# A change to a kernel

A Trainium2 kernel in raw Bass. Each change is traced through the code before it is run; then its result is given, and at the end why.

## The inputs

From the reference program:

~~~python
kernel_name = 'mk_adaln_d1_jaxref_r8_b1b5b4'
~~~

The reference program's inputs, by name, type and shape:

~~~text
L0_attn_x: float32 [4, 1024, 128]
L0_attn_ln_gamma: float32 [128]
L0_attn_ln_beta: float32 [128]
L0_attn_W_in: float32 [512, 128]
L0_attn_conv_w: float32 [256, 1, 4]
L0_attn_conv_b: float32 [256]
L0_attn_W_out: float32 [128, 256]
L0_attn_A: float32 [16, 16]
L0_attn_Bm: float32 [16, 256]
L0_attn_Cm: float32 [16, 256]
L0_ffn_router_w1: float32 [128, 128]
L0_ffn_router_w2: float32 [128, 16]
L0_ffn_w1: float32 [16, 128, 256]
L0_ffn_w2: float32 [16, 128, 256]
L0_ffn_w3: float32 [16, 256, 128]
L0_c: float32 [4, 128]
L0_wmod: float32 [128, 768]
~~~

## The kernel

This version passes the check below. Parts that the changes do not touch are left out, as marked.

~~~python
from contextlib import ExitStack
import concourse.bass as bass
from concourse import mybir
# ... lines 4 to 9 stand in the diff
STEPS = 8
LN_EPS = 1e-5
CAPACITY = 32
CONV_TAPS = 4
LOWEST = -3.4028234e38
class Order:
    def __init__(self, eng, sem):
        self.eng, self.sem, self.at = eng, sem, 0
    def after(self, ins):
        self.at += 1
        ins.then_inc(self.sem, 1)
        self.eng.wait_ge(self.sem, self.at)
def adaln_block(nc, x, vectors, w_mod, w_in_t, w_in_x, w_out_t, a_pair, c_m, b_m_t, router_w1,
                router_w2, w1, w2, w3, out):
    B, L, D = x.shape
    CH = L // STEPS
    INNER = w_in_t.shape[1] // 2
    M = INNER // P
    S = a_pair.shape[0]
    E, _, DFF = w1.shape
    FH = DFF // P
    G = 4
    NG = E // G
    HALF = STEPS // 2
    W = HALF * CH
    UNITS = 2 * B
    SLOTS = 8
    PAD = (STEPS - 1) * S
# ... lines 38 to 43 left out
    with ExitStack() as ctx:
        def sb(name, shape, dt=F32):
            return ctx.enter_context(nc.sbuf_tensor(name, shape, dt))
        def sem(name):
            return ctx.enter_context(nc.semaphore(name))
        bank = [ctx.enter_context(nc.psum_tensor(f"bank{i}", [P, W], F32)) for i in range(8)]
        ident = sb("ident", [P, P])
        ones = sb("ones", [P, P])
        minus_half = sb("minus_half", [P, STEPS])
        batch_row = sb("batch_row", [P, NG, B])
        select_last = sb("select_last", [S, P])
# ... lines 55 to 60 left out
        win_x = sb("win_x", [P, M, D])
        wout_t = sb("wout_t", [P, M, D])
        apair = sb("apair", [S, 2, S])
# ... lines 64 to 70 stand in the diff
        scale_a = sb("scale_a", [P, B, D])
        gates = sb("gates", [P, B, 2 * D])
        mod_b = sb("mod_b", [P, 2, B])
        wout_g = sb("wout_g", [P, B, M, D])
        powers = sb("powers", [S, 3, (STEPS + 1) * S])
        plain = sb("plain", [S, 3, 4, S])
        bin_w = sb("bin_w", [S, D])
        into_pad = sb("into_pad", [P, PAD + P])
        last_pad = sb("last_pad", [P, 2, PAD + P])
# ... lines 80 to 85 left out
        xs = sb("xs", [P, B, STEPS, D])
        hs = sb("hs", [P, B, STEPS, D])
        xhat = sb("xhat", [P, STEPS, D])
        xn = sb("xn", [P, STEPS, D])
        xn_t = sb("xn_t", [P, 2, STEPS, CH])
        u = sb("u", [P, M, STEPS, CH + 1])
        conv = sb("conv", [P, M, B, STEPS * CH])
# ... lines 93 to 100 left out
        xhat3 = sb("xhat3", [P, 2, HALF, D])
        h2_t = sb("h2_t", [P, 2, W])
        routed = xs
# ... lines 104 to 120 stand in the diff
        den = sb("den", [P, 1])
        rden = sb("rden", [P, 1])
        w_top = sb("w_top", [P, CAPACITY])
        slot_at = sb("slot_at", [P, 2, NG * B])
        slot_row = sb("slot_row", [P, NG * B], U32)
# ... lines 126 to 136 left out
        onehot, _ = over(conv, 0, BF16, NG, B, STEPS * CH)
# ... lines 138 to 143 left out
        parts, at = over(gate_z, at, BF16, NG, 3, B, D)
        in_x = [sem(f"in_x{b}") for b in range(B)]
        in_vec, in_wmod, in_win, in_winx, in_wout, in_a, in_bm = (
            sem(n) for n in ("in_vec", "in_wmod", "in_win", "in_winx", "in_wout", "in_a", "in_bm"))
        in_c, in_r1, in_r2 = sem("in_c"), sem("in_r1"), sem("in_r2")
        in_expert = [sem(f"in_expert{i}") for i in range(SLOTS)]
        const_ready = sem("const_ready")
        pool_order, dve_order, act_order = sem("pool_order"), sem("dve_order"), sem("act_order")
# ... lines 152 to 155 left out
        mod_ready = sem("mod_ready")
        gates_ready = sem("gates_ready")
        wout_ready = sem("wout_ready")
        pow_mm, pow_ready = sem("pow_mm"), sem("pow_ready")
        var_ready, rstd_ready = sem("var_ready"), sem("rstd_ready")
        xhat_ready, h_ready, xn_ready = sem("xhat_ready"), sem("h_ready"), sem("xn_ready")
        base_ready = sem("base_ready")
        tr_done, xnt_ready = sem("tr_done"), sem("xnt_ready")
        xz_mm, u_ready, xz_read = sem("xz_mm"), sem("u_ready"), sem("xz_read")
        scan_in = sem("scan_in")
        conv_done, silu_done = sem("conv_done"), sem("silu_done")
# ... lines 167 to 169 left out
        out_mm, x1_ready = sem("out_mm"), sem("x1_ready")
        xhat3_ready, stored = sem("xhat3_ready"), [sem("stored0"), sem("stored1")]
# ... lines 172 to 177 stand in the diff
        picked_in = [sem(f"picked_in{g}") for g in range(NG)]
# ... lines 179 to 181 left out
        hi_ready, mid_ready, lo_ready, rest_ready = (
            sem("hi_ready"), sem("mid_ready"), sem("lo_ready"), sem("rest_ready"))
        onehot_ready = sem("onehot_ready")
        scatter_mm, final_ready = sem("scatter_mm"), sem("final_ready")
        out_stored = sem("out_stored")
        tr_bank = bank[0:2]
# ... lines 188 to 196 stand in the diff
            sp.dma_start(vec[:, :], vectors).then_inc(in_vec, 16)
            sp.dma_start(xs[:, 0], x_rows[0]).then_inc(in_x[0], 16)
            sp.dma_start(wmod[:, :], w_mod).then_inc(in_wmod, 16)
            sp.dma_start(apair[:, :, :], a_pair).then_inc(in_a, 16)
# ... lines 201 to 204 left out
            for b in range(2, B):
                sp.dma_start(xs[:, b], x_rows[b]).then_inc(in_x[b], 16)
            sp.dma_start(wout_t[:, :, :], w_out_t).then_inc(in_wout, 16)
            sp.dma_start(r1[:, :], router_w1).then_inc(in_r1, 16)
# ... lines 209 to 215 stand in the diff
                sp.dma_start(experts[:, s, DFF:2 * DFF], w2[e]).then_inc(in_expert[s], 16)
                sp.dma_start(experts[:, s, 2 * DFF:].rearrange("p (f d) -> p f d", f=FH), w3[e]).then_inc(
# ... lines 218 to 237 left out
        def _(pool):
            order = Order(pool, pool_order)
            order.after(pool.memset(ident[:, :], 0.0))
            pool.affine_select(out=ident[:, :], in_=ident[:, :], compare_op=ALU.not_equal, fill=1.0, base=0,
                               pattern=[[-1, P]], channel_multiplier=1).then_inc(const_ready, 1)
            pool.memset(minus_half[:, :], -0.5).then_inc(const_ready, 1)
            def power(kind, b, j0, n, count):
# ... lines 245 to 285 stand in the diff
            pool.wait_ge(stored[0], 16 * B)
            pool.wait_ge(stored[1], 16 * B)
            for t in range(NG * B):
# ... lines 289 to 292 left out
            for g in range(NG):
                pool.wait_ge(hi_ready, g + 1)
                pool.tensor_tensor(rest, value, parts[:, g, 0], ALU.subtract).then_inc(rest_ready, 1)
                pool.wait_ge(mid_ready, g + 1)
# ... lines 297 to 304 stand in the diff
                act.activation(shift_a[:, b, :], xz_bank[b][:, 0:D], ACT.Copy).then_inc(mod_ready, 1)
            act.wait_ge(mod_mm, B + 1)
# ... lines 307 to 319 stand in the diff
                        act.wait_ge(xz_mm, 8 * (b - 1))
                    act.activation(xn_t[:, b % 2, hf * HALF:(hf + 1) * HALF, :], tr_bank[hf][:, :],
                                   ACT.Identity, scale=gamma, bias=beta).then_inc(xnt_ready, 1)
                n = 8 * b
                for hf in range(2):
# ... lines 325 to 332 stand in the diff
                        act.activation(conv[:, m, b, hf * W:(hf + 1) * W], src[:, :], ACT.Identity,
                                       scale=conv_w[:, CONV_TAPS * m + 3:CONV_TAPS * m + 4],
                                       bias=conv_b[:, m:m + 1]).then_inc(xz_read, 1)
                for hf in range(2):
                    for m in range(M):
                        n += 1
# ... lines 339 to 350 stand in the diff
                act.activation(h2_t[:, hf, :], tr3_bank[:, :], ACT.Identity, scale=mod_b[:, 1, b:b + 1],
                               bias=mod_b[:, 0, b:b + 1]).then_inc(h2_ready, 1)
                act.wait_ge(router_mm, k + 1)
                act.wait_ge(base_ready, B)
# ... lines 355 to 371 stand in the diff
                    act.wait_ge(ffn_mm, G * (g - 1))
# ... lines 373 to 377 left out
            def part(g, i):
                if i == 0:
                    act.wait_ge(value_ready, g + 1)
                    act.activation(parts[:, g, 0], value, ACT.Copy).then_inc(hi_ready, 1)
                elif i == 1:
                    act.wait_ge(rest_ready, 2 * g + 1)
                    act.activation(parts[:, g, 1], rest, ACT.Copy).then_inc(mid_ready, 1)
                else:
                    act.wait_ge(rest_ready, 2 * g + 2)
                    act.activation(parts[:, g, 2], rest, ACT.Copy).then_inc(lo_ready, 1)
            chosen_norm(0)
            for e in range(E):
                g, q = e // G, e % G
                act.wait_ge(ffn_mm, e + 1)
                if e >= 2:
# ... lines 393 to 402 stand in the diff
        def _(pe):
# ... lines 404 to 408 left out
                          stop=True).then_inc(mod_mm, 1)
# ... lines 410 to 439 stand in the diff
                    pe.wait_ge(xn_ready, 2 * b + hf + 1)
# ... lines 441 to 447 left out
                for part in range(2):
                    for hf in range(2):
                        pe.wait_ge(xnt_ready, 2 * b + hf + 1)
                        for m in range(M):
# ... lines 452 to 456 left out
                            pe.matmul(xz_bank[n % 4][:, :], win_t[:, part * INNER + m * P:part * INNER + (m + 1) * P],
                                      xn_t[:, b % 2, hf * HALF:(hf + 1) * HALF, :], start=True, stop=True
                                      ).then_inc(xz_mm, 1)
# ... lines 460 to 470 stand in the diff
                ins = pe.matmul(small_bank[:, 0:B * 16], last_pad[:, 0, PAD - S * i:PAD - S * i + P],
# ... lines 472 to 507 left out
            for n in range(UNITS + 2):
                if n < UNITS:
# ... lines 510 to 514 left out
                    for m in range(M):
                        for k in range(HALF):
                            ins = pe.matmul(sc_bank[m][:, k * CH:(k + 1) * CH],
# ... lines 518 to 531 stand in the diff
                    pe.wait_ge(y_ready, 2 * (k1 + 1))
# ... lines 533 to 535 left out
                    for k in range(HALF):
                        for m in range(M):
                            ins = pe.matmul(out_bank[:, k * D:(k + 1) * D], y[:, k1 % 2, m, k * P:(k + 1) * P],
                                            wout_g[:, b, m, :], start=(m == 0), stop=(m == M - 1))
# ... lines 540 to 565 stand in the diff
                    pe.wait_ge(pickt_ready, g)
                for b in range(B):
                    ins = pe.transpose(ptr_bank[:, b * P:(b + 1) * P], picked[:, g, b, :], ident[:, :])
# ... lines 569 to 583 left out
            for e in range(E):
# ... lines 585 to 594 left out
                                        stop=True)
# ... lines 596 to 617 stand in the diff
            order = Order(dve, dve_order)
            dve.memset(ones[:, :], 1.0).then_inc(ones_ready, 1)
            def ln_stats(kind, src, stats, b, j0, n):
# ... lines 621 to 625 left out
                total, gap, m2, gap2 = (tmp[:, k, 0:n] for k in range(4))
# ... lines 627 to 642 stand in the diff
            def conv_taps(b, m):
                if m == 0:
                    dve.wait_ge(xz_read, 8 * b + 4)
                acc = conv[:, m, b].rearrange("p (j c) -> p j c", c=CH)
                for s in range(1, CONV_TAPS):
                    w = conv_w[:, CONV_TAPS * m + 3 - s:CONV_TAPS * m + 4 - s]
                    dve.scalar_tensor_tensor(out=acc[:, s:, :], in0=u[:, m, 0:STEPS - s, 1:], scalar=w,
                                             in1=acc[:, s:, :], op0=ALU.mult, op1=ALU.add)
                    ins = dve.scalar_tensor_tensor(out=acc[:, 0:s, :], in0=u[:, m, STEPS - s:, 0:CH], scalar=w,
                                                   in1=acc[:, 0:s, :], op0=ALU.mult, op1=ALU.add)
# ... lines 653 to 664 stand in the diff
                if b > 0:
                    dve.wait_ge(gates_ready, b)
                order.after(dve.tensor_scalar(gate_sign, raw, 0.0, 2.0, ALU.is_ge, ALU.mult))
                order.after(dve.scalar_tensor_tensor(out=gate_size, in0=gate_sign, scalar=-1.0, in1=raw,
                                                     op0=ALU.add, op1=ALU.mult))
# ... lines 670 to 719 stand in the diff
                    ins = dve.scalar_tensor_tensor(out=wout_g[:, b, m, :], in0=wout_t[:, m, :], scalar=0.5,
                                                   in1=gates[:, b, 0:D], op0=ALU.mult, op1=ALU.mult)
# ... lines 722 to 742 left out
            dve.tensor_tensor(y1[:, :, :].rearrange("p b C -> p (b C)"), y1[:, :, :].rearrange("p b C -> p (b C)"),
# ... lines 744 to 750 stand in the diff
                    dve.wait_ge(silu_done, 2 * (b + 1))
                    if n >= 2:
                        dve.wait_ge(out_mm, n - 1)
                    for m in range(M):
                        dve.wait_ge(sc_mm, 2 * n + m + 1)
                        dve.tensor_tensor(conv[:, m, b, cols], conv[:, m, b, cols], sc_bank[m][:, :],
                                          ALU.add).then_inc(sc_read, 1)
                        dve.wait_ge(sc_read, 2 * n + m + 1)
# ... lines 759 to 773 stand in the diff
                    dve.wait_ge(out_mm, k1 + 1)
                    dve.wait_ge(base_ready, b + 1)
                    rows = hs[:, b, hf * HALF:(hf + 1) * HALF, :].rearrange("p j d -> p (j d)")
# ... lines 777 to 811 stand in the diff
            def one_hot(t):
                dve.tensor_scalar(onehot[:, t // B, t % B, :], token_of[:, :, :].rearrange("p j c -> p (j c)"),
                                  slot_at[:, 0, t:t + 1], None, ALU.is_equal).then_inc(onehot_ready, 1)
            def expert_value(g):
# ... lines 816 to 818 left out
                for b in range(B):
                    ins = dve.scalar_tensor_tensor(out=value[:, b, :], in0=eout_bank[:, b * D:(b + 1) * D],
# ... lines 821 to 871 left out
~~~

## The check

Each version is built for the chip and then run in the instruction-level simulator with its race detector on. The run must end, and the outputs must be finite and agree with the reference within bounds. A version can fail by a data race, a semaphore race, a deadlock, NaN or inf, wrong values, a read of memory that it has not written, or a refusal by the build. The simulator fills memory that was never written with NaN and refuses most reads of bytes that still belong to an earlier tile.

## Change 1, to the kernel above

~~~diff
--- before.py
+++ after.py
@@ -4,6 +4,7 @@
 F32 = mybir.dt.float32
 BF16 = mybir.dt.bfloat16
 U32 = mybir.dt.uint32
+I32 = mybir.dt.int32
 ALU = mybir.AluOpType
 ACT = mybir.ActivationFunctionType
 P = 128
@@ -64,7 +65,10 @@
         bm_t = sb("bm_t", [P, M, S])
         c_block = sb("c_block", [P, STEPS, INNER])
         r1 = sb("r1", [P, P])
-        r2 = sb("r2", [P, 32])
+        r2 = sb("r2", [P, 2, 2 * E])
+        next_half = sb("next_half", [P, P])
+        lane = sb("lane", [P, 1], I32)
+        half_start = sb("half_start", [P, 1])
         experts = sb("experts", [P, SLOTS, 2 * DFF + FH * D])
         cond_s = sb("cond_s", [P, B])
         shift_a = sb("shift_a", [P, B, D])
@@ -104,17 +108,24 @@
         st1 = sb("st1", [P, STEPS, 6])
         st2 = sb("st2", [P, STEPS, 6])
         tmp = sb("tmp", [P, 4, STEPS])
-        mean = sb("mean", [P, 3, B, STEPS])
+        neg_mean = sb("neg_mean", [P, 3, B, STEPS])
+        neg_shift = sb("neg_shift", [P, 3, B, STEPS])
         var = sb("var", [P, 3, B, STEPS])
         rstd = sb("rstd", [P, 3, B, STEPS])
-        logits = sb("logits", [P, CH, STEPS])
-        left = xn[:, :, :].rearrange("p j d -> p (j d)")
-        exps = xhat[:, :, :].rearrange("p j d -> p (j d)")
-        top = sb("top", [P, CAPACITY])
-        top_at = sb("top_at", [P, CAPACITY], U32)
-        top_at_f = sb("top_at_f", [P, CAPACITY])
-        neg_max = sb("neg_max", [P, 1])
-        exp_all = sb("exp_all", [P, 1])
+        CH2 = CH // 2
+        logits = sb("logits", [P, CH2, STEPS])
+        left = xn[:, 0:HALF, :].rearrange("p j d -> p (j d)")
+        exps = xhat[:, 0:HALF, :].rearrange("p j d -> p (j d)")
+        found = sb("found", [P, 2 * CAPACITY])
+        found_at = sb("found_at", [P, CAPACITY], U32)
+        neg_max = sb("neg_max", [P, 2])
+        half_max = sb("half_max", [P, 2])
+        half_sum = sb("half_sum", [P, 2])
+        half_part = sb("half_part", [P, 2])
+        best = sb("best", [P, CAPACITY])
+        best_token = sb("best_token", [P, CAPACITY])
+        keep = sb("keep", [P, CAPACITY])
+        exp_all = sb("exp_all", [P, 2])
         exp_top = sb("exp_top", [P, 1])
         e_top = sb("e_top", [P, CAPACITY])
         rz = sb("rz", [P, 1])
@@ -172,6 +183,7 @@
         tr3_done, h2_ready, router_mm, routed_ready = (
             sem("tr3_done"), sem("h2_ready"), sem("router_mm"), sem("routed_ready"))
         logits_mm, logits_ready = sem("logits_mm"), sem("logits_ready")
+        found_ready, other_mm, merged = sem("found_ready"), sem("other_mm"), sem("merged")
         max_ready, exp_ready, top_ready, weights_ready = (
             sem("max_ready"), sem("exp_ready"), sem("top_ready"), sem("weights_ready"))
         slots_mm, slots_ready = sem("slots_mm"), sem("slots_ready")
@@ -188,9 +200,12 @@
         xz_bank = bank[2:6]
         y_bank, small_bank = bank[6], bank[7]
         sc_bank, out_bank, tr3_bank, router_bank = bank[2:4], bank[4], bank[0], bank[1]
-        logit_bank = bank[5:7]
+        logit_bank, other_bank = bank[5], bank[6]
         ptr_bank, slot_bank, ffn_bank, eout_bank = bank[0], (bank[1], bank[7]), bank[2:4], bank[4]
         scatter_bank = [bank[5], bank[6], bank[7]]
+        VAR1 = [1, 2] + [2 * b for b in range(2, B)]
+        VAR2 = [min(2 * b + 3, B + b + 1) for b in range(B)]
+        POW = (0, 5, 8)
         block = ctx.enter_context(nc.Block())
         @block.sync
         def _(sp):
@@ -209,7 +224,8 @@
             sp.wait_ge(const_ready, 4)
             for j in range(STEPS):
                 sp.dma_start(c_block[S * j:S * (j + 1), j, :], c_m).then_inc(in_c, 16)
-            sp.dma_start(r2[:, 0:E], router_w2).then_inc(in_r2, 16)
+            sp.dma_start(r2[:, 0, 0:E], router_w2).then_inc(in_r2, 16)
+            sp.dma_start(r2[:, 1, E:2 * E], router_w2).then_inc(in_r2, 16)
             def load_expert(e):
                 s = e % SLOTS
                 sp.dma_start(experts[:, s, 0:DFF], w1[e]).then_inc(in_expert[s], 16)
@@ -245,41 +261,60 @@
                 pool.wait_ge(var_ready, count)
                 pool.tensor_tensor(rstd[:, kind, b, j0:j0 + n], var[:, kind, b, j0:j0 + n],
                                    minus_half[:, 0:n], ALU.pow).then_inc(rstd_ready, 1)
-            pool.memset(r2[:, :], 0.0).then_inc(const_ready, 1)
+            def power(kind, b, j0, n, count):
+                pool.wait_ge(var_ready, count)
+                r = rstd[:, kind, b, j0:j0 + n]
+                ins = pool.tensor_tensor(r, var[:, kind, b, j0:j0 + n], minus_half[:, 0:n], ALU.pow)
+                if kind != 1:
+                    order.after(ins)
+                    ins = pool.tensor_tensor(neg_shift[:, kind, b, j0:j0 + n], neg_mean[:, kind, b, j0:j0 + n], r,
+                                             ALU.mult)
+                ins.then_inc(rstd_ready, 1)
+            pool.memset(r2[:, :, :], 0.0).then_inc(const_ready, 1)
             pool.memset(c_block[:, :, :], 0.0).then_inc(const_ready, 1)
+            power(0, 0, 0, STEPS, 1)
             pool.memset(into_pad[:, 0:PAD], 0.0).then_inc(const_ready, 1)
             pool.memset(last_pad[:, :, 0:PAD], 0.0).then_inc(const_ready, 1)
             order.after(pool.memset(select_last[:, :], 0.0))
             pool.affine_select(out=select_last[:, :], in_=select_last[:, :], compare_op=ALU.not_equal,
                                fill=1.0, base=PAD, pattern=[[-1, P]], channel_multiplier=1
                                ).then_inc(const_ready, 1)
-            power(0, 0, 0, STEPS, 1)
+            power(0, 1, 0, STEPS, 2)
             pool.memset(u[:, :, :, 0:1], 0.0).then_inc(const_ready, 1)
             pool.memset(carry2[:, :, 0:1], 0.0).then_inc(const_ready, 1)
             pool.memset(carry1[:, :, 0:1], 0.0).then_inc(const_ready, 1)
             def per_row(table, b):
                 return table[:, b, 0:D].unsqueeze(1).to_broadcast([P, STEPS, D])
+            def modulated(b):
+                pool.wait_ge(xhat_ready, b + 1)
+                pool.wait_ge(mod_ready, b + 1)
+                order.after(pool.tensor_tensor(hs[:, b], xhat[:, :, :], per_row(scale_a, b), ALU.mult))
+                pool.tensor_tensor(hs[:, b], hs[:, b], per_row(shift_a, b), ALU.add).then_inc(h_ready, 1)
             def base(b):
                 pool.wait_ge(xn_ready, 2 * (b + 1))
                 pool.wait_ge(gates_ready, B)
                 order.after(pool.tensor_tensor(hs[:, b], hs[:, b], per_row(gates, b), ALU.mult))
                 pool.tensor_tensor(hs[:, b], hs[:, b], xs[:, b], ALU.add).then_inc(base_ready, 1)
+            modulated(0)
             for b in range(B):
-                pool.wait_ge(xhat_ready, b + 1)
-                pool.wait_ge(mod_ready, b + 1)
-                order.after(pool.tensor_tensor(hs[:, b], xhat[:, :, :], per_row(scale_a, b), ALU.mult))
-                pool.tensor_tensor(hs[:, b], hs[:, b], per_row(shift_a, b), ALU.add).then_inc(h_ready, 1)
+                power(1, b, 0, STEPS, VAR2[b])
                 if b + 1 < B:
-                    power(0, b + 1, 0, STEPS, 2 * b + 2)
-                power(1, b, 0, STEPS, 2 * b + 3 if b + 1 < B else 2 * B)
+                    modulated(b + 1)
                 if b > 0:
                     base(b - 1)
+                if b + 2 < B:
+                    power(0, b + 2, 0, STEPS, VAR1[b + 2])
             base(B - 1)
             pool.wait_ge(xz_mm, 8 * B)
             pool.iota(token_of[:, :, :], pattern=[[1, STEPS], [STEPS, CH]], base=0, channel_multiplier=0,
                       allow_small_or_imprecise_dtypes=True).then_inc(const_ready, 1)
             pool.iota(batch_row[:, :, :], pattern=[[0, NG], [L, B]], base=0, channel_multiplier=0,
                       allow_small_or_imprecise_dtypes=True).then_inc(const_ready, 1)
+            pool.iota(lane[:, :], pattern=[[0, 1]], base=0, channel_multiplier=1).then_inc(const_ready, 1)
+            order.after(pool.memset(next_half[:, :], 0.0))
+            pool.affine_select(out=next_half[:, :], in_=next_half[:, :], compare_op=ALU.not_equal,
+                               fill=1.0, base=-E, pattern=[[-1, P]], channel_multiplier=1
+                               ).then_inc(const_ready, 1)
             for n in range(UNITS):
                 power(2, n // 2, (n % 2) * HALF, HALF, 2 * B + n + 1)
             pool.wait_ge(slots_ready, 1)
@@ -297,8 +332,33 @@
                 pool.tensor_tensor(rest, rest, parts[:, g, 1], ALU.subtract).then_inc(rest_ready, 1)
         @block.scalar
         def _(act):
+            def norm(kind, dst, src, b, j0, n, ready):
+                act.wait_ge(rstd_ready, ready)
+                for j in range(n):
+                    ins = act.activation(dst(j), src(j), ACT.Identity, scale=rstd[:, kind, b, j0 + j:j0 + j + 1],
+                                         bias=neg_shift[:, kind, b, j0 + j:j0 + j + 1])
+                return ins
+            def first_norm(b):
+                if b > 0:
+                    act.wait_ge(h_ready, b)
+                norm(0, lambda j: xhat[:, j, :], lambda j: xs[:, b, j, :], b, 0, STEPS, VAR1[b]
+                     ).then_inc(xhat_ready, 1)
+            def silu_conv(b, m):
+                act.wait_ge(conv_done, 2 * b + m + 1)
+                act.activation(conv[:, m, b], conv[:, m, b], ACT.Silu).then_inc(silu_done, 1)
+            def power_steps(r):
+                for k, n in enumerate((1, 2, 4)):
+                    act.wait_ge(pow_mm, POW[r] + k + 1)
+                    ins = act.activation(powers[:, r, (n + 1) * S:(2 * n + 1) * S], small_bank[0:S, 0:n * S], ACT.Copy)
+                    if n == 4 and r < 2:
+                        act.activation(powers[:, r + 1, S:2 * S], small_bank[0:S, 3 * S:4 * S], ACT.Copy)
+                        ins = act.activation(plain[:, r + 1, 0, :], small_bank[0:S, 4 * S:5 * S], ACT.Copy)
+                    elif n < 4:
+                        ins = act.activation(plain[:, r, k + 1, :], small_bank[0:S, n * S:(n + 1) * S], ACT.Copy)
+                    ins.then_inc(pow_ready, 1)
             act.wait_ge(in_vec, 16)
             act.activation(cond_s[:, :], cond, ACT.Silu).then_inc(cond_ready, 1)
+            first_norm(0)
             for b in range(B):
                 act.wait_ge(mod_mm, b + 1)
                 act.activation(scale_a[:, b, :], xz_bank[b][:, D:2 * D], ACT.Identity, bias=1.0)
@@ -307,13 +367,20 @@
             act.activation(mod_b[:, 0, :], small_bank[:, 0:B], ACT.Copy)
             act.activation(mod_b[:, 1, :], small_bank[:, B:2 * B], ACT.Identity, bias=1.0
                            ).then_inc(mod_ready, 1)
-            def silu_conv(b):
-                for m in range(M):
-                    act.wait_ge(conv_done, 2 * b + m + 1)
-                    act.activation(conv[:, m, b], conv[:, m, b], ACT.Silu).then_inc(silu_done, 1)
+            act.wait_ge(const_ready, 1)
+            act.wait_ge(in_a, 16)
+            for r in range(3):
+                act.activation(powers[:, r, 0:S], ident[0:S, 0:S], ACT.Copy)
+            act.activation(powers[:, 0, S:2 * S], apair[:, 1, :], ACT.Copy)
+            act.activation(plain[:, 0, 0, :], apair[:, 0, :], ACT.Copy).then_inc(pow_ready, 1)
+            power_steps(0)
+            act.wait_ge(pow_mm, 4)
+            act.activation(bin_w[:, :], small_bank[0:S, 0:D], ACT.Copy).then_inc(pow_ready, 1)
+            act.wait_ge(pow_mm, 5)
+            act.activation(into_pad[:, PAD:], small_bank[:, 0:P], ACT.Copy).then_inc(pow_ready, 1)
             for b in range(B):
-                if b > 0:
-                    silu_conv(b - 1)
+                if b + 1 < B:
+                    first_norm(b + 1)
                 for hf in range(2):
                     act.wait_ge(tr_done, 2 * b + hf + 1)
                     if b > 1:
@@ -325,8 +392,10 @@
                     for m in range(M):
                         n += 1
                         act.wait_ge(xz_mm, n)
-                        if n == 1:
+                        if b == 0:
                             act.wait_ge(const_ready, 8)
+                        else:
+                            act.wait_ge(conv_done, 2 * b)
                         src = xz_bank[(n - 1) % 4]
                         act.activation(u[:, m, hf * HALF:(hf + 1) * HALF, 1:],
                                        src[:, :].rearrange("p (j c) -> p j c", c=CH), ACT.Copy)
@@ -339,12 +408,27 @@
                         act.wait_ge(xz_mm, n)
                         act.activation(gate_z[:, m, b, hf * W:(hf + 1) * W], xz_bank[(n - 1) % 4][:, :],
                                        ACT.Tanh, scale=0.5).then_inc(xz_read, 1)
+                if b in (1, 2):
+                    power_steps(b)
+                    if b == 2:
+                        act.wait_ge(pow_mm, 12)
+                        act.activation(last_pad[:, 0, PAD:], small_bank[:, 0:P], ACT.Copy)
+                        act.activation(last_pad[:, 1, PAD:], small_bank[:, P:2 * P], ACT.Copy).then_inc(pow_ready, 1)
+                if b > 0:
+                    for m in range(M):
+                        silu_conv(b - 1, m)
             act.wait_ge(scan_in, B)
             act.activation(y1[:, :, :], y_bank[:, :], ACT.Copy).then_inc(scan_step, 1)
-            silu_conv(B - 1)
+            for m in range(M):
+                silu_conv(B - 1, m)
             for n in range(2, UNITS + 2):
                 k = n - 2
                 b, hf = k // 2, k % 2
+                if k >= 2:
+                    act.wait_ge(tr3_done, k - 1)
+                    act.wait_ge(stored[hf], 16 * (k // 2))
+                norm(2, lambda j: xhat3[:, hf, j, :], lambda j: hs[:, b, hf * HALF + j, :], b, hf * HALF, HALF,
+                     2 * B + k + 1).then_inc(xhat3_ready, 1)
                 act.wait_ge(tr3_done, k + 1)
                 if k >= 2:
                     act.wait_ge(router_mm, k - 1)
@@ -355,17 +439,12 @@
                 act.activation(routed[:, b, hf * HALF:(hf + 1) * HALF, :],
                                router_bank[:, :].rearrange("p (j c) -> p j c", c=CH), ACT.Silu
                                ).then_inc(routed_ready, 1)
-            act.wait_ge(logits_mm, 1)
-            act.activation(logits[:, :, 0:HALF].rearrange("p c j -> p j c"),
-                           logit_bank[0][:, :].rearrange("p (j c) -> p j c", c=CH), ACT.Copy
-                           ).then_inc(logits_ready, 1)
             act.wait_ge(max_ready, 1)
-            act.wait_ge(logits_ready, 2)
             act.activation(exps, logits[:, :, :].rearrange("p c j -> p (c j)"), ACT.Exp, bias=neg_max[:, 0:1],
-                           accum_out=exp_all[:, 0:1]).then_inc(exp_ready, 1)
-            act.wait_ge(top_ready, 1)
-            act.activation(e_top[:, :], top[:, :], ACT.Exp, bias=neg_max[:, 0:1],
-                           accum_out=exp_top[:, 0:1]).then_inc(exp_ready, 1)
+                           accum_out=half_sum[:, 0:1]).then_inc(exp_ready, 1)
+            act.wait_ge(max_ready, 2)
+            act.activation(e_top[:, :], best[:, :], ACT.Exp, bias=neg_max[:, 1:2], accum_out=exp_top[:, 0:1])
+            act.activation(half_part[:, :], half_max[:, :], ACT.Exp, bias=neg_max[:, 1:2]).then_inc(exp_ready, 1)
             def chosen_norm(g):
                 act.wait_ge(ptr_done, g + 1)
                 if g >= 2:
@@ -393,10 +472,13 @@
                     act.wait_ge(hidden_ready, e - 1)
                 act.activation(silu_g[:, e % 2, :], ffn_bank[e % 2][:, 0:FH * P], ACT.Silu
                                ).then_inc(silu_g_ready, 1)
-                if g >= 1 and q >= 1:
-                    part(g - 1, q - 1)
-                if q == G - 1 and g + 1 < NG:
+                if g >= 1 and q >= 2:
+                    part(g - 1, q - 2)
+                if g >= 2 and q == 0:
+                    part(g - 2, 2)
+                if q == 1 and g + 1 < NG:
                     chosen_norm(g + 1)
+            part(NG - 2, 2)
             for i in range(3):
                 part(NG - 1, i)
         @block.tensor
@@ -410,30 +492,24 @@
             pe.matmul(small_bank[:, 0:B], wmod[:, 3 * D:4 * D], cond_s[:, :], start=True, stop=True)
             pe.matmul(small_bank[:, B:2 * B], wmod[:, 4 * D:5 * D], cond_s[:, :], start=True, stop=True
                       ).then_inc(mod_mm, 1)
-            step = 0
-            for r in range(3):
+            def power_products(r):
                 tb = powers[:, r, :]
                 for k, n in enumerate((1, 2, 4)):
-                    step += 1
-                    pe.wait_ge(pow_ready, step)
-                    pe.matmul(y_bank[0:S, 0:n * S], plain[:, r, k, :], tb[:, S:(n + 1) * S], start=True,
+                    pe.wait_ge(pow_ready, (1, 6, 9)[r] + k)
+                    pe.matmul(small_bank[0:S, 0:n * S], plain[:, r, k, :], tb[:, S:(n + 1) * S], start=True,
                               stop=True)
-                    pe.matmul(y_bank[0:S, n * S:(n + 1) * S], tb[:, n * S:(n + 1) * S], plain[:, r, k, :],
+                    pe.matmul(small_bank[0:S, n * S:(n + 1) * S], tb[:, n * S:(n + 1) * S], plain[:, r, k, :],
                               start=True, stop=True).then_inc(pow_mm, 1)
+            power_products(0)
             pe.wait_ge(in_bm, 16)
             pe.wait_ge(in_winx, 16)
-            pe.wait_ge(pow_ready, 10)
+            pe.wait_ge(pow_ready, 4)
             for m in range(M):
-                ins = pe.matmul(y_bank[0:S, 0:D], bm_t[:, m, :], win_x[:, m, :], start=(m == 0),
+                ins = pe.matmul(small_bank[0:S, 0:D], bm_t[:, m, :], win_x[:, m, :], start=(m == 0),
                                 stop=(m == M - 1))
             ins.then_inc(pow_mm, 1)
-            pe.wait_ge(pow_ready, 11)
-            pe.matmul(y_bank[:, 0:P], bin_w[:, :], powers[:, 0, 0:P], start=True, stop=True)
-            pe.wait_ge(const_ready, 7)
-            for r in (1, 2):
-                ins = pe.matmul(y_bank[:, r * P:(r + 1) * P], select_last[:, :], powers[:, r, 0:P], start=True,
-                                stop=True)
-            ins.then_inc(pow_mm, 1)
+            pe.wait_ge(pow_ready, 5)
+            pe.matmul(small_bank[:, 0:P], bin_w[:, :], powers[:, 0, 0:P], start=True, stop=True).then_inc(pow_mm, 1)
             pe.wait_ge(in_win, 16)
             for b in range(B):
                 for hf in range(2):
@@ -460,11 +536,23 @@
                             n += 1
                     if part == 0:
                         if b == 0:
-                            pe.wait_ge(pow_ready, 12)
+                            pe.wait_ge(pow_ready, 6)
+                            pe.wait_ge(const_ready, 5)
                         for i in range(STEPS):
                             ins = pe.matmul(y_bank[:, b * CH:(b + 1) * CH], into_pad[:, PAD - S * i:PAD - S * i + P],
                                             xn_t[:, b % 2, i, :], start=(i == 0), stop=(i == STEPS - 1))
                         ins.then_inc(scan_in, 1)
+                if b in (1, 2):
+                    power_products(b)
+                    if b == 2:
+                        pe.wait_ge(pow_ready, 12)
+                        pe.wait_ge(const_ready, 7)
+                        for r in (1, 2):
+                            ins = pe.matmul(small_bank[:, (r - 1) * P:r * P], select_last[:, :],
+                                            powers[:, r, 0:P], start=True, stop=True)
+                        ins.then_inc(pow_mm, 1)
+            pe.wait_ge(pow_ready, 13)
+            pe.wait_ge(const_ready, 6)
             pe.wait_ge(scan_step, 1)
             y1v = y1[:, :, :].rearrange("p b (C i) -> p b C i", i=STEPS)
             for i in range(STEPS):
@@ -518,14 +606,6 @@
                                             c_block[:, hf * HALF + k, m * P:(m + 1) * P], y1[:, b, :],
                                             start=True, stop=True)
                         ins.then_inc(sc_mm, 1)
-                if n >= 2:
-                    k2 = n - 2
-                    pe.wait_ge(xhat3_ready, k2 + 1)
-                    if k2 >= 1:
-                        pe.wait_ge(h2_ready, k2)
-                    for k in range(HALF):
-                        ins = pe.transpose(tr3_bank[:, k * P:(k + 1) * P], xhat3[:, k2 % 2, k, :], ident[:, :])
-                    ins.then_inc(tr3_done, 1)
                 if 1 <= n <= UNITS:
                     k1 = n - 1
                     b = k1 // 2
@@ -540,26 +620,43 @@
                     ins.then_inc(out_mm, 1)
                 if n >= 2:
                     k2 = n - 2
+                    pe.wait_ge(xhat3_ready, k2 + 1)
+                    if k2 >= 1:
+                        pe.wait_ge(h2_ready, k2)
+                    for k in range(HALF):
+                        ins = pe.transpose(tr3_bank[:, k * P:(k + 1) * P], xhat3[:, k2 % 2, k, :], ident[:, :])
+                    ins.then_inc(tr3_done, 1)
+                if n >= 2:
+                    k2 = n - 2
                     pe.wait_ge(h2_ready, k2 + 1)
                     pe.wait_ge(in_r1, 16)
                     if k2 >= 1:
                         pe.wait_ge(routed_ready, k2)
                     pe.matmul(router_bank[:, :], r1[:, :], h2_t[:, k2 % 2, :], start=True, stop=True
                               ).then_inc(router_mm, 1)
-            pe.wait_ge(in_r2, 16)
+            pe.wait_ge(in_r2, 32)
             pe.wait_ge(routed_ready, UNITS)
-            for hf in range(2):
+            for h in range(2):
                 for b in range(B):
-                    ins = pe.matmul(logit_bank[hf][32 * b:32 * b + 32, :], r2[:, :],
-                                    routed[:, b, hf * HALF:(hf + 1) * HALF, :], start=True, stop=True)
-                ins.then_inc(logits_mm, 1)
+                    ins = pe.matmul(logit_bank[32 * b:32 * b + 32, :], r2[:, h, :],
+                                    routed[:, b, :, h * (CH // 2):(h + 1) * (CH // 2)], start=(h == 0), stop=(h == 1))
+            ins.then_inc(logits_mm, 1)
+            pe.wait_ge(const_ready, 14)
+            pe.wait_ge(found_ready, 1)
+            pe.matmul(other_bank[:, 0:2 * CAPACITY], next_half[:, :], found[:, :], start=True, stop=True
+                      ).then_inc(other_mm, 1)
             pick = ident[:, :].rearrange("p (b r q) -> p q r b", b=B, q=G)
-            for what, (src, ready) in enumerate(((top_at_f, 1), (w_top, 2))):
-                pe.wait_ge(weights_ready, ready)
+            for what, src in enumerate((best_token, w_top)):
+                pe.wait_ge(weights_ready, what + 1)
                 for q in range(G):
                     ins = pe.matmul(slot_bank[what][32 * q:32 * q + 32, 0:NG * B], src[:, :],
                                     pick[:, q, 0:NG, :], start=True, stop=True)
                 ins.then_inc(slots_mm, 1)
+                if what == 0:
+                    pe.wait_ge(exp_ready, 1)
+                    pe.wait_ge(merged, 1)
+                    pe.matmul(other_bank[:, 2 * CAPACITY:2 * CAPACITY + 1], next_half[:, :], half_sum[:, 0:1],
+                              start=True, stop=True).then_inc(other_mm, 1)
             def pick_transposes(g):
                 pe.wait_ge(picked_in[g], 16 * B)
                 if g >= 1:
@@ -596,22 +693,32 @@
                 ins.then_inc(ffn_mm, 1)
                 if q == 0 and g >= 1:
                     expert_out(g - 1)
-                if q == 2 and g + 1 < NG:
+                if q == 1 and g + 1 < NG:
                     pick_transposes(g + 1)
             expert_out(NG - 1)
-            pe.wait_ge(onehot_ready, NG * B)
-            pe.wait_ge(lo_ready, NG)
-            for n in range(UNITS):
+            def scatter(n, g):
                 b, hf = n // 2, n % 2
-                if n >= 3:
-                    pe.wait_ge(final_ready, n - 2)
                 for k in range(HALF):
                     j = hf * HALF + k
-                    for g in range(NG):
-                        for part in range(3):
-                            ins = pe.matmul(scatter_bank[n % 3][:, k * D:(k + 1) * D],
-                                            onehot[:, g, b, j * CH:(j + 1) * CH], parts[:, g, part, b, :],
-                                            start=(g == 0 and part == 0), stop=(g == NG - 1 and part == 2))
+                    for i in range(3):
+                        ins = pe.matmul(scatter_bank[n % 3][:, k * D:(k + 1) * D],
+                                        onehot[:, g, b, j * CH:(j + 1) * CH], parts[:, g, i, b, :],
+                                        start=(g == 0 and k == 0 and i == 0),
+                                        stop=(g == NG - 1 and k == HALF - 1 and i == 2))
+                return ins
+            AHEAD = 3
+            pe.wait_ge(onehot_ready, NG * B)
+            pe.wait_ge(lo_ready, NG - 1)
+            for n in range(AHEAD):
+                for g in range(NG - 1):
+                    scatter(n, g)
+            pe.wait_ge(lo_ready, NG)
+            for n in range(AHEAD):
+                scatter(n, NG - 1).then_inc(scatter_mm, 1)
+            for n in range(AHEAD, UNITS):
+                pe.wait_ge(final_ready, n - 2)
+                for g in range(NG):
+                    ins = scatter(n, g)
                 ins.then_inc(scatter_mm, 1)
         @block.vector
         def _(dve):
@@ -627,16 +734,20 @@
                 dve.tensor_tensor(gap, mu_e, mu_o, ALU.subtract)
                 dve.tensor_tensor(total, mu_e, mu_o, ALU.add)
                 order.after(dve.tensor_tensor(m2, m2_e, m2_o, ALU.add))
-                dve.tensor_scalar(mean[:, kind, b, j0:j0 + n], total, 0.5, None, ALU.mult)
+                dve.tensor_scalar(neg_mean[:, kind, b, j0:j0 + n], total, -0.5, None, ALU.mult)
                 dve.tensor_scalar(m2, m2, 1.0 / D, LN_EPS, ALU.mult, ALU.add)
                 order.after(dve.tensor_tensor(gap2, gap, gap, ALU.mult))
                 dve.scalar_tensor_tensor(out=var[:, kind, b, j0:j0 + n], in0=gap2, scalar=0.25, in1=m2,
                                          op0=ALU.mult, op1=ALU.add).then_inc(var_ready, 1)
-            def normalise(kind, dst, src, b, j0, n):
-                for j in range(n):
-                    ins = dve.tensor_scalar(dst(j), src(j), mean[:, kind, b, j0 + j:j0 + j + 1],
-                                            rstd[:, kind, b, j0 + j:j0 + j + 1], ALU.subtract, ALU.mult)
-                return ins
+            def second_norm(b):
+                dve.wait_ge(rstd_ready, VAR2[b])
+                if b > 0:
+                    dve.wait_ge(tr_done, 2 * b)
+                for j in range(STEPS):
+                    ins = dve.tensor_scalar(xn[:, j, :], hs[:, b, j, :], neg_mean[:, 1, b, j:j + 1],
+                                            rstd[:, 1, b, j:j + 1], ALU.add, ALU.mult)
+                    if j % HALF == HALF - 1:
+                        ins.then_inc(xn_ready, 1)
             def stats_a(b):
                 dve.wait_ge(in_x[b], 16)
                 ln_stats(0, lambda j: xs[:, b, j, :], st1, b, 0, STEPS)
@@ -653,12 +764,13 @@
                     if s < CONV_TAPS - 1:
                         order.after(ins)
                 ins.then_inc(conv_done, 1)
-            stats_a(0)
             dve.wait_ge(ones_ready, 1)
             dve.wait_ge(cond_ready, 1)
             for b in range(B):
                 dve.tensor_scalar(cond_rows[:, b, :], ones[:, :], cond_s[:, b:b + 1], None, ALU.mult
                                   ).then_inc(cond_rows_ready, 1)
+            stats_a(0)
+            stats_a(1)
             for b in range(B):
                 dve.wait_ge(mod_ready, b + 1)
                 raw = xz_bank[b][:, 2 * D:4 * D]
@@ -670,50 +782,15 @@
                 order.after(dve.tensor_scalar(gate_size, gate_size, 0.25, None, ALU.max))
                 dve.scalar_tensor_tensor(out=gates[:, b, :], in0=gate_sign, scalar=-1.0,
                                          in1=gate_size, op0=ALU.add, op1=ALU.mult).then_inc(gates_ready, 1)
-            dve.wait_ge(const_ready, 1)
-            dve.wait_ge(in_a, 16)
-            for r in range(3):
-                dve.tensor_copy(powers[:, r, 0:S], ident[0:S, 0:S])
-            dve.tensor_copy(powers[:, 0, S:2 * S], apair[:, 1, :])
-            dve.tensor_copy(plain[:, 0, 0, :], apair[:, 0, :]).then_inc(pow_ready, 1)
-            step = 0
-            for r in range(3):
-                for k, n in enumerate((1, 2, 4)):
-                    step += 1
-                    dve.wait_ge(pow_mm, step)
-                    ins = dve.tensor_copy(powers[:, r, (n + 1) * S:(2 * n + 1) * S], y_bank[0:S, 0:n * S])
-                    if n == 4 and r < 2:
-                        dve.tensor_copy(powers[:, r + 1, S:2 * S], y_bank[0:S, 3 * S:4 * S])
-                        ins = dve.tensor_copy(plain[:, r + 1, 0, :], y_bank[0:S, 4 * S:5 * S])
-                    elif n < 4:
-                        ins = dve.tensor_copy(plain[:, r, k + 1, :], y_bank[0:S, n * S:(n + 1) * S])
-                    ins.then_inc(pow_ready, 1)
-            dve.wait_ge(pow_mm, 10)
-            dve.tensor_copy(bin_w[:, :], y_bank[0:S, 0:D]).then_inc(pow_ready, 1)
-            dve.wait_ge(pow_mm, 11)
-            dve.wait_ge(const_ready, 6)
-            dve.tensor_copy(into_pad[:, PAD:], y_bank[:, 0:P])
-            dve.tensor_copy(last_pad[:, 0, PAD:], y_bank[:, P:2 * P])
-            dve.tensor_copy(last_pad[:, 1, PAD:], y_bank[:, 2 * P:3 * P]).then_inc(pow_ready, 1)
             for b in range(B):
-                if b > 0:
-                    dve.wait_ge(h_ready, b)
-                dve.wait_ge(rstd_ready, 1 if b == 0 else 2 * b)
-                normalise(0, lambda j: xhat[:, j, :], lambda j: xs[:, b, j, :], b, 0, STEPS
-                          ).then_inc(xhat_ready, 1)
-                if b + 1 < B:
-                    stats_a(b + 1)
-                if b > 0:
-                    conv_taps(b - 1, 0)
                 dve.wait_ge(h_ready, b + 1)
                 ln_stats(1, lambda j: hs[:, b, j, :], st2, b, 0, STEPS)
                 if b > 0:
+                    conv_taps(b - 1, 0)
                     conv_taps(b - 1, 1)
-                    dve.wait_ge(tr_done, 2 * b)
-                dve.wait_ge(rstd_ready, 2 * b + 3 if b + 1 < B else 2 * B)
-                for hf in range(2):
-                    normalise(1, lambda j: xn[:, hf * HALF + j, :], lambda j: hs[:, b, hf * HALF + j, :], b,
-                              hf * HALF, HALF).then_inc(xn_ready, 1)
+                second_norm(b)
+                if b + 2 < B:
+                    stats_a(b + 2)
             dve.wait_ge(in_wout, 16)
             for b in range(B):
                 for m in range(M):
@@ -744,7 +821,10 @@
                               tr_bank[1][:, :], ALU.add).then_inc(state_ready, 1)
             conv_taps(B - 1, 0)
             conv_taps(B - 1, 1)
-            for n in range(UNITS + 2):
+            dve.wait_ge(const_ready, 13)
+            order.after(dve.tensor_scalar(lane[:, :], lane[:, :], E, None, ALU.bitwise_and))
+            order.after(dve.tensor_scalar(half_start[:, :], lane[:, :], float(L // 2 // E), None, ALU.mult))
+            for n in range(UNITS + 1):
                 if n < UNITS:
                     b, hf = n // 2, n % 2
                     cols = slice(hf * W, (hf + 1) * W)
@@ -759,15 +839,6 @@
                         dve.scalar_tensor_tensor(out=y[:, n % 2, m, :], in0=gate_z[:, m, b, cols], scalar=1.0,
                                                  in1=conv[:, m, b, cols], op0=ALU.add, op1=ALU.mult
                                                  ).then_inc(y_ready, 1)
-                if n >= 2:
-                    k2 = n - 2
-                    b, hf = k2 // 2, k2 % 2
-                    dve.wait_ge(rstd_ready, 2 * B + k2 + 1)
-                    if k2 >= 2:
-                        dve.wait_ge(tr3_done, k2 - 1)
-                        dve.wait_ge(stored[hf], 16 * (k2 // 2))
-                    normalise(2, lambda j: xhat3[:, hf, j, :], lambda j: hs[:, b, hf * HALF + j, :], b,
-                              hf * HALF, HALF).then_inc(xhat3_ready, 1)
                 if 1 <= n <= UNITS:
                     k1 = n - 1
                     b, hf = k1 // 2, k1 % 2
@@ -777,35 +848,51 @@
                     dve.tensor_tensor(rows, rows, out_bank[:, :], ALU.add).then_inc(x1_ready, 1)
                     dve.wait_ge(x1_ready, k1 + 1)
                     ln_stats(2, lambda j: hs[:, b, hf * HALF + j, :], st1, b, hf * HALF, HALF)
-            dve.wait_ge(logits_mm, 2)
-            dve.tensor_copy(logits[:, :, HALF:].rearrange("p c j -> p j c"),
-                            logit_bank[1][:, :].rearrange("p (j c) -> p j c", c=CH)).then_inc(logits_ready, 1)
-            dve.wait_ge(logits_ready, 2)
+            dve.wait_ge(logits_mm, 1)
+            order.after(dve.tensor_copy(logits[:, :, :].rearrange("p c j -> p j c"),
+                                        logit_bank[:, :].rearrange("p (j c) -> p j c", c=CH // 2)))
             flat = logits[:, :, :].rearrange("p c j -> p (c j)")
             for r in range(CAPACITY // 8):
                 src = flat if r == 0 else left
-                eight = top[:, 8 * r:8 * r + 8]
+                eight = found[:, 8 * r:8 * r + 8]
                 order.after(dve.max(eight, src))
                 if r == 0:
-                    dve.tensor_scalar(neg_max[:, :], top[:, 0:1], -1.0, None, ALU.mult).then_inc(max_ready, 1)
-                ins = dve.max_index(top_at[:, 8 * r:8 * r + 8], eight, src)
+                    dve.tensor_scalar(neg_max[:, 0:1], found[:, 0:1], -1.0, None, ALU.mult).then_inc(max_ready, 1)
+                ins = dve.max_index(found_at[:, 8 * r:8 * r + 8], eight, src)
                 if r + 1 < CAPACITY // 8:
-                    order.after(dve.match_replace(left, eight, src, LOWEST))
-                else:
-                    ins.then_inc(top_ready, 1)
-            dve.wait_ge(top_ready, 1)
-            dve.tensor_copy(top_at_f[:, :], top_at[:, :]).then_inc(weights_ready, 1)
+                    ins = dve.match_replace(left, eight, src, LOWEST)
+                order.after(ins)
+            dve.tensor_scalar(found[:, CAPACITY:], found_at[:, :], half_start[:, 0:1], None, ALU.add
+                              ).then_inc(found_ready, 1)
+            dve.wait_ge(other_mm, 1)
+            other = other_bank[:, CAPACITY - 1::-1]
+            other_token = other_bank[:, 2 * CAPACITY - 1:CAPACITY - 1:-1]
+            dve.tensor_tensor(keep[:, :], found[:, 0:CAPACITY], other, ALU.is_ge)
+            dve.tensor_tensor(best[:, :], found[:, 0:CAPACITY], other, ALU.max)
+            order.after(dve.tensor_tensor(best_token[:, :], found[:, CAPACITY:], other_token, ALU.subtract))
+            order.after(dve.tensor_tensor(best_token[:, :], best_token[:, :], keep[:, :], ALU.mult))
+            dve.tensor_tensor(best_token[:, :], best_token[:, :], other_token, ALU.add).then_inc(weights_ready, 1)
+            dve.tensor_copy(half_max[:, 0:1], found[:, 0:1])
+            order.after(dve.tensor_copy(half_max[:, 1:2], other_bank[:, 0:1]))
+            merged_at = dve.tensor_tensor(neg_max[:, 1:2], half_max[:, 0:1], half_max[:, 1:2], ALU.max)
+            merged_at.then_inc(merged, 1)
+            dve.wait_ge(slots_mm, 1)
+            dve.wait_ge(const_ready, 12)
+            dve.tensor_tensor(slot_row[:, :], slot_bank[0][:, 0:NG * B], batch_row[:, :, :].rearrange("p g b -> p (g b)"),
+                              ALU.add).then_inc(slots_ready, 1)
+            dve.tensor_copy(slot_at[:, 0, :], slot_bank[0][:, 0:NG * B])
+            dve.wait_ge(merged, 1)
+            dve.tensor_scalar(neg_max[:, 1:2], neg_max[:, 1:2], -1.0, None, ALU.mult).then_inc(max_ready, 1)
+            dve.wait_ge(other_mm, 2)
+            order.after(dve.tensor_copy(half_sum[:, 1:2], other_bank[:, 2 * CAPACITY:2 * CAPACITY + 1]))
             dve.wait_ge(exp_ready, 2)
-            order.after(dve.reciprocal(rz[:, :], exp_all[:, :]))
+            order.after(dve.tensor_tensor(exp_all[:, :], half_part[:, :], half_sum[:, :], ALU.mult))
+            order.after(dve.tensor_tensor(exp_all[:, 0:1], exp_all[:, 0:1], exp_all[:, 1:2], ALU.add))
+            order.after(dve.reciprocal(rz[:, :], exp_all[:, 0:1]))
             order.after(dve.tensor_scalar(den[:, :], exp_top[:, :], rz[:, 0:1], 1e-9, ALU.mult, ALU.add))
             order.after(dve.reciprocal(rden[:, :], den[:, :]))
             dve.tensor_scalar(w_top[:, :], e_top[:, :], rz[:, 0:1], rden[:, 0:1], ALU.mult, ALU.mult
                               ).then_inc(weights_ready, 1)
-            dve.wait_ge(slots_mm, 1)
-            dve.wait_ge(const_ready, 12)
-            dve.tensor_copy(slot_at[:, 0, :], slot_bank[0][:, 0:NG * B])
-            dve.tensor_tensor(slot_row[:, :], slot_bank[0][:, 0:NG * B], batch_row[:, :, :].rearrange("p g b -> p (g b)"),
-                              ALU.add).then_inc(slots_ready, 1)
             dve.wait_ge(slots_mm, 2)
             dve.tensor_copy(slot_at[:, 1, :], slot_bank[1][:, 0:NG * B]).then_inc(slots_ready, 1)
             dve.wait_ge(slots_ready, 2)
~~~

### Trace

1. Hunks in order.
   - I32 is added. `r2` becomes `[P, 2, 2*E]`; `next_half`, `lane` and `half_start` are new.
   - `mean` becomes `neg_mean`, with `neg_shift` beside it. `logits`, `left` and `exps` are halved. `found`, `best`, `keep` and the half_* tiles are new.
   - Semaphores `found_ready`, `other_mm`, `merged` are new. `other_bank` is bank 6. VAR1, VAR2, POW are tables.
   - SP issues two r2 loads.
   - Pool gets a new `power`, a new order, an iota `lane`, and a memset and affine_select for `next_half`.
   - Act takes the first and third norms and the power copies; `part` and `chosen_norm` move.
   - PE moves the powers to `small_bank`, splits logits by half, swaps halves through `next_half`, and splits the scatter by g.
   - DVE loses the norms and power copies, and merges the halves.

2. Sizes. `pick` and the 32-row output blocks give B=4. PAD+P, `W` and `S*STEPS` fit S=16, CH=128, D=128, L=1024, with W=512. `r2` was 32 wide, so 2*E=32 and E=16, NG=4, UNITS=8. On space, `logits` gives back 2048 bytes per partition; `next_half` 512, `neg_shift` 384, r2 128, and `found`, `best` and the rest take about 500. No growth.

3. Statistics counters. DVE posts var_ready: a(0)=1, a(1)=2, second(0)=3, a(2)=4, second(1)=5, a(3)=6, second(2)=7, second(3)=8. Pool posts rstd in the order (0,0),(0,1),(1,0),(0,2),(1,1),(0,3),(1,2),(1,3), which is 1..8. VAR1=[1,2,4,6] and VAR2=[3,5,7,8] match both. Unit k of kind 2 uses 9+k on both sides.

4. Does Pool read `neg_mean` too early? It is written before `order.after(... gap2 ...)`, whose wait precedes the instruction that posts var_ready, and VectorE is strict FIFO. `neg_shift` follows `order.after(ins)`, so the Pool read of fresh `rstd` is waited for.

5. `xhat`, now written by Act. `first_norm(b)` waits `h_ready >= b`, meaning modulated(b-1) has read it. Pool reads after `xhat_ready >= b+1`. For b=0, Act needs rstd 1, which needs stats_a(0), which DVE reaches after cond_ready, posted by Act just before. No cycle. The bytes of `xs` are covered through in_x, var and rstd. Where `gate_sign` and `gate_size` live is left out, so an overlay there cannot be judged.

6. Batch loop as a possible deadlock. Act b=1: first_norm(2) needs h_ready 2 (Pool modulated(1), fed by first_norm(1) in trip 0) and rstd 4 (DVE stats_a(2), after second_norm(0), which needs rstd 3). Then tr_done 3 needs xn_ready 3; DVE reaches it through conv_taps(0,·), needing only xz_read 4 from Act's b=0. Act's `act.wait_ge(conv_done, 2 * b)` = 2 is met by those taps, ahead of second_norm(1). Trip b=2: h_ready 3, rstd 6, conv_done 4, same shape. Trip b=3 has no first_norm. The wait also protects `u`, whose old cover was the earlier silu_conv.

7. Power chain. pow_ready: 1 initial, 2,3,4 for r=0, 5 bin_w, 6 into_pad, 7–9, 10–12, then 13 last_pad. PE waits 1,2,3 / 4 / 5 / 6,7,8 / 9,10,11 / 12 / 13. pow_mm: 1–3, 4, 5, 6–8, 9–11, 12; Act waits POW[r]+k+1 give 1–3, 6–8, 9–11. Each rewrite of `small_bank` follows Act's copy. The first follows the mod_b copies, because pow_ready 1 is posted later on the same FIFO queue. The `scan_in` matmuls accumulate in `y_bank`, a different bank.

8. Removed DVE waits `const_ready 6`, `pow_mm`, `in_a`. PE now waits const 5 before into_pad, 7 before select_last and 6 before last_pad use; Act waits in_a and const 1. Pool's const order is ident 1, minus_half 2, r2 3, c_block 4, into_pad 5, last_pad 6, select_last 7, u 8, carries 9–10, token_of 11, batch_row 12, lane 13, next_half 14. SP's wait of 4 still covers r2 and c_block. The two r2 loads share in_r2, but the only printed wait is for the full 32.

9. Third norm on Act. For k>=2 it waits `tr3_done, k - 1` and `stored[hf], 16 * (k // 2)`, the same two waits DVE had. PE at n runs out(k1), then transposes(k2), then router. Act's norm k2 follows router_mm k2, which PE issued in trip n-1. DVE waits on out_mm n within PE trip n. Last trips n=8, 9: DVE ends at n=8 with x1 for unit 7, and Act ends with k=7.

10. Logits. `logit_bank[32b:32b+32]` has start at h=0 and accumulates at h=1, with b inside. Does start of b=1 break b=0's group? The Trainium skill's "PSUM — Partial Sum Buffer" says has_written is cleared per bank × 32-partition quadrant, and each b has its own. The zero columns of r2 leave half 0 in lanes 0–15 and half 1 in lanes 16–31. The moving operand is 8×64=512 columns, one bank.

11. Lane offset. lane & 16 is 0 or 16, times 1024/2/16=32 gives 0 or 512, exactly the token offset, since flat index is c*8+j over 64 chunks. The Trainium skill's "DVE: scalar operands, raw-bit mode" takes such an immediate as raw bits; E is a Python int against int32 tiles. How the builder encodes it is not printed, so a small doubt remains. Both instructions follow const 13 and are ordered.

12. Merge. `next_half` is 1 at p=i+16, so row m of the product is found[m+16]; rows 112 and up get 0, finite. The reversed slices give columns 31..0 and 63..32, 32 elements each. max(a[i], b[31-i]) of two descending lists is the top 32 set. Tokens are (f-o)*keep+o, with order waits between dependent steps. Each DVE instruction has at most one PSUM input. Whether the AP class takes a negative slice step is not shown; the engine has step -1.

13. Could PE's second write to `other_bank` meet a DVE read? PE waits `merged, 1`, posted after the half_max copy from that bank; DVE reads again after other_mm 2. PE also waits exp_ready 1 for half_sum. Act's exp 1 needs only max_ready 1. The chain weights 1 → slots_mm 1 → max 2 → other_mm 2 → exp 2 → weights 2 has no back edge. The denominator is exp(m0-M)s0+exp(m1-M)s1, correct and positive. `pick` selects e<16 in each block, so junk upper lanes meet zeros while finite.

14. `slot_row` now precedes the slot_at copy. Pool's wait of slots_ready 1 follows slot_row; one_hot comes behind slots_ready 2, posted later on DVE.

15. Parts order on Act: (0,0),(0,1) in g=1; (0,2),(1,0),(1,1) in g=2; (1,2),(2,0),(2,1) in g=3; then (2,2),(3,0..2). Pool overwrites `rest` for g+1 only after hi_ready g+2, which comes after part(g,2). chosen_norm(g+1) at q=1 follows PE's transposes at q=1; its wait ffn_mm 4g is already passed. The value buffer's waits are left out.

16. Scatter. Start occurs only at g=0,k=0,i=0, so later k columns find clear bits, overwrite, then accumulate; n=0,1,2 use banks 5,6,7. Those banks' last DVE readers precede onehot_ready 16. lo_ready 3 covers parts of g 0–2, and lo_ready 4 the last. From n=3, final_ready n-2 frees the bank.

17. Weighing: no printed line yields a race, cycle or wrong number. The riskiest new access is the reuse of `other_bank` for the half sums, closed by `pe.wait_ge(merged, 1)`. What remains is the integer immediate, the negative slices, and hidden overlays. The forecast is a pass.

Verdict before the run: it passes the check (chance of passing: 80 in 100).

### Result

The version failed with a data race.

~~~text
RaceCondition: Single-core race (core 0)
READ(minus_half) without proper synchronization with prior op WRITE(minus_half) which is Pool instruction #8, but this READ is only synchronized with Pool instructions through #5.
Prior Instruction I-165 :  PL Memset out=[dt.float32@minus_half_set:[[8, 128], [1, 8]]] mode=Const constant=3204448256  update:S[const_ready]++1
Current Instruction I-169 :  PL TensorTensor wait:S[var_ready]>=1 out=[dt.float32@rstd_set:[[96, 128], [1, 8]]] in=[dt.float32@var_set:[[96, 128], [1, 8]], dt.float32@minus_half_set:[[8, 128], [1, 8]]] op=AluOpType.pow  update:S[pool_order]++1
~~~

## Trying a fix

The prior write is the Pool memset of `minus_half`, I-165, Pool instruction #8, which posts `const_ready`. The reading instruction is I-169, the `pow` of `power(0, 0, 0, STEPS, 1)`, which knows Pool only through #5. Pool's sole printed same-engine wait before it is the `order.after` on the `ident` memset; `var_ready >= 1` orders DVE work and says nothing about that memset. Before the change this call stood behind `order.after(pool.memset(select_last[:, :], 0.0))`, whose wait also covered `minus_half`. The change moved the call ahead of that wait. A repair has to supply a wait or an explicit drain that covers the memset. `const_ready` counts the `ident` select as 1 and `minus_half` as 2, so a wait for 2 before the call suffices and keeps the early placement. `power(0, 1, 0, STEPS, 2)` and later calls already follow the `select_last` wait.

~~~diff
--- before.py
+++ after.py
@@ -273,4 +273,5 @@
             pool.memset(r2[:, :, :], 0.0).then_inc(const_ready, 1)
             pool.memset(c_block[:, :, :], 0.0).then_inc(const_ready, 1)
+            pool.wait_ge(const_ready, 2)
             power(0, 0, 0, STEPS, 1)
             pool.memset(into_pad[:, 0:PAD], 0.0).then_inc(const_ready, 1)
~~~

The `pow` now follows the second `const_ready` increment, so the `minus_half` write is complete. All four increments posted before the wait come from earlier Pool instructions, so no cycle arises, and the uncounted ones follow the counted ones on the same engine. No count or space changes. Faults that this early stop may have hidden remain possible: the integer immediate on `lane`, the negative slices of `other_bank`, and overlays in left-out lines. They keep the forecast below certainty. Chance of passing: 80 in 100.

The patched version passed the check.

The run confirms that the missing wait on the `minus_half` memset was the fault and that the doubts named in the forecast stop nothing; the patched version was not run on a chip. The patch cures the ordering by a completion wait and keeps the early call. It gives up only the freedom of that `pow` to start before the memset completes. The same wait at the head of the new `power` would serve too.

## Why change 1 failed

The rule that decides the case comes from the message: to the check, a Pool read needs a wait or an explicit drain that covers the Pool write, even in program order. Before the change, the wait on the later `select_last` memset gave that cover.

On chip (not run), both operands cover 128 partitions from the same start, so each Q7 core reads only what it wrote. The GPSIMD page places the stale read where a different core wrote, and each core finishes its share before the next instruction. Only the checker objects, by that page; it gives no explicit landing guarantee within one core.

The trace in hindsight. Step 4 is true as far as it goes, but incomplete. It traced `neg_mean` into `power` and the fresh `rstd` through `order.after(ins)`, but never the `pow` operand `minus_half[:, 0:n]`.

Step 8 listed "minus_half 2" in Pool's const order, yet matched those counts only with waits on PE, Act and SP. It was assumed, without being said, that Pool's own program order covers Pool's own read. Step 17's "no printed line yields a race" was therefore false, and its list of what remains left this read out.

The kernel's own use of `order.after` for Pool write-then-read pairs pointed to the rule. Between the `minus_half` memset and the new call, the printed code has only the `r2` and `c_block` memsets and no Pool wait.

The immediate and negative-slice doubts in steps 11 and 12 did not come true: the patched version keeps those lines and passed.

To carry over. When a Pool instruction moves earlier past an `order.after`, list every operand, constants included, that the same engine wrote, and find a remaining wait that covers each write. A wait on another engine's semaphore does not cover them unless that engine had itself waited for those writes; `var_ready` here did not.
